# A change to a kernel

A Trainium2 kernel in raw Bass. Each change is traced through the code before it is run; then its result is given, and at the end why.

## The inputs

From the reference program:

~~~python
kernel_name = 'mk_seq_preln_d2_jaxref_r8_b1bc8b'
~~~

The reference program's inputs, by name, type and shape:

~~~text
L0_attn_x: float32 [8, 256, 128]
L0_attn_Wqkv: float32 [128, 384]
L0_attn_Wproj: float32 [128, 128]
L0_attn_cascade_w: float32 [15]
L0_ffn_w1_w: float32 [512, 128]
L0_ffn_w1_s: float32 [512]
L0_ffn_w2_w: float32 [512, 128]
L0_ffn_w2_s: float32 [512]
L0_ffn_h1_w: float32 [512, 512]
L0_ffn_h1_s: float32 [512]
L0_ffn_h2_w: float32 [512, 512]
L0_ffn_h2_s: float32 [512]
L0_ffn_w3_w: float32 [128, 512]
L0_ffn_w3_s: float32 [128]
L1_attn_W_q: float32 [128, 128]
L1_attn_W_k: float32 [128, 128]
L1_attn_W_v: float32 [128, 128]
L1_attn_W_o: float32 [128, 128]
L1_attn_R: float32 [8, 16]
L1_ffn_gate_w: float32 [128, 8]
L1_ffn_gate_b: float32 [8]
L1_ffn_w1: float32 [8, 128, 512]
L1_ffn_w3: float32 [8, 128, 512]
L1_ffn_w2: float32 [8, 512, 128]
~~~

## The kernel

This version passes the check below. Parts that the changes do not touch are left out, as marked.

~~~python
from contextlib import ExitStack
import numpy as np
import concourse.bass as bass
from concourse import mybir
ALU = mybir.AluOpType
ACT = mybir.ActivationFunctionType
F32 = mybir.dt.float32
BF16 = mybir.dt.bfloat16
I32 = mybir.dt.int32
AX = mybir.AxisListType
P = 128
B, T, D = 8, 256, 128
TB = T // P
# ... lines 14 to 36 left out
def layer_norm(nc, r, turn):
    tag = f"ln{turn}"
    centred, squared, var_ready, root_ready, dve_step, normed, turned = r.norm_sems
    with ExitStack() as ctx:
# ... lines 41 to 48 left out
        def _(dve):
            dve.wait_ge(r.x_loaded, 16)
            nc.vector.tensor_reduce(total, r.x[:], AX.X, ALU.add).then_inc(dve_step, 1)
            dve.wait_ge(dve_step, 8 * turn + 1)
            nc.vector.tensor_scalar(mean, total, 1.0 / D, None, ALU.mult).then_inc(dve_step, 1)
            dve.wait_ge(dve_step, 8 * turn + 2)
            nc.vector.tensor_tensor(r.xn[:], r.x[:], wide(mean), ALU.subtract).then_inc(centred, 1)
            dve.wait_ge(squared, turn + 1)
            nc.vector.tensor_reduce(ss, sq[:], AX.X, ALU.add).then_inc(dve_step, 1)
            dve.wait_ge(dve_step, 8 * turn + 3)
            nc.vector.tensor_scalar(var, ss, 1.0 / D, EPS, ALU.mult, ALU.add).then_inc(var_ready, 1)
            dve.wait_ge(root_ready, turn + 1)
            nc.vector.reciprocal(rec, root).then_inc(dve_step, 1)
            dve.wait_ge(dve_step, 8 * turn + 4)
            nc.vector.tensor_tensor(t1, rec, rec, ALU.mult).then_inc(dve_step, 1)
            dve.wait_ge(dve_step, 8 * turn + 5)
            nc.vector.tensor_tensor(t2, t1, var, ALU.mult).then_inc(dve_step, 1)
            dve.wait_ge(dve_step, 8 * turn + 6)
            nc.vector.tensor_scalar(t1, t2, -0.5, 1.5, ALU.mult, ALU.add).then_inc(dve_step, 1)
            dve.wait_ge(dve_step, 8 * turn + 7)
            nc.vector.tensor_tensor(t2, rec, t1, ALU.mult).then_inc(dve_step, 1)
            dve.wait_ge(dve_step, 8 * turn + 8)
# ... lines 71 to 75 left out
        def _(act):
            act.wait_ge(centred, turn + 1)
            nc.scalar.activation(sq[:], r.xn[:], ACT.Square).then_inc(squared, 1)
            act.wait_ge(var_ready, turn + 1)
            nc.scalar.activation(root, var, ACT.Sqrt).then_inc(root_ready, 1)
            for c in range(NCH):
                act.wait_ge(turned, NCH * turn + c + 1)
                nc.scalar.activation(r.xnT[:, c * CH:(c + 1) * CH], tp[:, c, :], ACT.Copy)
        @block.tensor
        def _(pe):
            pe.wait_ge(r.ident_ready, 16 * 3)
            for c in range(NCH):
                pe.wait_ge(normed, NCH * turn + c + 1)
# ... lines 89 to 220 left out
def cascade_attention(nc, r):
    with ExitStack() as ctx:
# ... lines 223 to 277 left out
        def _(pe):
# ... lines 279 to 302 left out
            def turn(hh, i):
                b = i % B
                n = hh * 2 * B + i
                t = pt[:, b % 2, :]
                pe.wait_ge(exped, 2 * n + 5)
                pe.wait_ge(copied, n + 1)
                nc.tensor.transpose(t[:, 0:P], prob[:, b, 0, 0:P], r.ident[:])
                nc.tensor.transpose(t[:, P:2 * P], prob[:, b, 1, 0:P], r.ident[:])
                nc.tensor.transpose(t[:, 2 * P:3 * P], prob[:, b, 1, P:T], r.ident[:]).then_inc(turned, 1)
# ... lines 312 to 324 left out
            rounds(pe, (0, scores), (TURN_LAG, turn), (WEIGH_LAG, weigh))
# ... lines 326 to 550 left out
                    act.wait_ge(up, n * 2 * HT + k + 1)
                    act.wait_ge(mult, n * 2 * HT + k + 1)
                    nc.scalar.activation(gate[:, k % 2, :], pg[:, k % 2, :], ACT.Silu).then_inc(gated, 1)
        @block.vector
        def _(dve):
            def wide(s):
                return s.unsqueeze(2).broadcast_to((P, NB, E))
            count = [0]
            def link(ins):
                count[0] += 1
                ins.then_inc(step, 1)
                dve.wait_ge(step, count[0])
            dve.wait_ge(r.moe_w_loaded, 16 * 5)
            dve.wait_ge(logits_ready, 1)
            link(nc.vector.tensor_tensor(logit[:], pl[:, 0:NB * E].rearrange("p (n e) -> p n e", e=E),
                                         r.gate_b[:].unsqueeze(1).broadcast_to((P, NB, E)), ALU.add))
            link(nc.vector.tensor_reduce(top, logit[:], AX.X, ALU.max))
            link(nc.vector.tensor_tensor(logit[:], logit[:], wide(top), ALU.subtract))
            dve.wait_ge(exped, 1)
            link(nc.vector.tensor_reduce(total, prob[:, :, 0:E], AX.X, ALU.add))
            link(nc.vector.reciprocal(rtotal, total))
            link(nc.vector.tensor_tensor(prob[:, :, 0:E], prob[:, :, 0:E], wide(rtotal), ALU.mult))
            link(nc.vector.memset(prob[:, :, E:2 * E], -1.0))
            for n in range(NB):
                ins = nc.vector.max(best[:, n, :], prob[:, n, 0:E])
            link(ins)
            link(nc.vector.memset(seek[:], -1.0))
            link(nc.vector.tensor_copy(seek[:, :, 0:2], best[:, :, 0:2]))
            for n in range(NB):
                ins = nc.vector.match_replace(rest[:, n, :], seek[:, n, :], prob[:, n, :], -2.0)
            link(ins)
            link(nc.vector.tensor_tensor(picked[:], rest[:, :, 0:E], prob[:, :, 0:E], ALU.not_equal))
            link(nc.vector.tensor_tensor(pair, best[:, :, 0], best[:, :, 1], ALU.add))
            link(nc.vector.reciprocal(rtotal, pair))
            link(nc.vector.tensor_tensor(comb[:], prob[:, :, 0:E], wide(rtotal), ALU.mult))
            link(nc.vector.tensor_tensor(comb[:], comb[:], picked[:], ALU.mult))
            nc.vector.memset(small[:, 3, 0:1], 0.0).then_inc(mult, 2)
            nc.vector.memset(small[:, 3, 1:2], 0.0).then_inc(used, 2)
            nc.vector.memset(small[:, 3, 2:3], 0.0).then_inc(added, 1)
            with dve.Fori(0, NCH) as c:
                def add_expert(e):
                    dve.wait_ge(used, (c * E + e) * HT + HT + 2)
                    for j in range(BPC):
                        own = r.x[:, bass.ds(c * BPC + j, 1), :].rearrange("p o d -> p (o d)")
                        weight = comb[:, bass.ds(c * BPC + j, 1), e:e + 1].rearrange("p o d -> p (o d)")
                        nc.vector.scalar_tensor_tensor(own, po[:, j, 0:P], weight, own,
                                                       ALU.mult, ALU.add).then_inc(added, 1)
                for e in range(E):
                    u0 = (c * E + e) * HT
                    for f in range(HT):
                        dve.wait_ge(gated, u0 + f + 1)
                        dve.wait_ge(used, u0 + f + 1)
                        nc.vector.tensor_tensor(hid[:, f % 2, :], pu[:, f % 2, :], gate[:, f % 2, :],
                                                ALU.mult).then_inc(mult, 1)
                        if e and f == 0:
                            add_expert(e - 1)
                add_expert(E - 1)
        @block.sync
        def _(sp):
            for c in range(NCH):
                sp.wait_ge(added, (c + 1) * E * BPC + 1)
                sp.dma_start(out_dram.rearrange("b (a p) d -> p (b a) d", p=P)[:, c * BPC:(c + 1) * BPC, :],
                             r.x[:, c * BPC:(c + 1) * BPC, :]).then_inc(stored, 16)
            sp.wait_ge(stored, 16 * NCH)
def hash_bits(nc, r):
    with ExitStack() as ctx:
        def sem(name):
            return ctx.enter_context(nc.semaphore(f"hb_{name}"))
        bits = ctx.enter_context(nc.sbuf_tensor("hb_bits", [P, TB, H, 2, BITS], BF16))
        rows = ctx.enter_context(nc.sbuf_tensor("hb_rows", [P, H * BITS], F32))
        ph = ctx.enter_context(nc.psum_tensor("hb_ph", [P, TB, CH], F32))
        pt = ctx.enter_context(nc.psum_tensor("hb_pt", [P, TB, 2 * NG, P], BF16))
        cleared, hash_loaded, hashed, signed, turned, spread = (
            sem("cleared"), sem("hash_loaded"), sem("hashed"), sem("signed"), sem("turned"), sem("spread"))
        block = ctx.enter_context(nc.Block())
        @block.sync
        def _(sp):
            sp.wait_ge(cleared, 1)
            for h in range(H):
                sp.dma_start(rows[h * HD:(h + 1) * HD, h * BITS:(h + 1) * BITS], r.hash_dram).then_inc(hash_loaded, 16)
# ... lines 631 to 641 stand in the diff
                    for g in range(NG):
                        last = nc.tensor.transpose(pt[:, tb, g, :],
# ... lines 644 to 649 stand in the diff
            nc.vector.memset(r.start[:, 0:1], 0.0).then_inc(signed, 2 * TB)
            nc.vector.memset(r.start[:, 1:2], 0.0).then_inc(spread, 3 * TB)
            with dve.Fori(0, B) as b:
                for tb in range(TB):
                    dve.wait_ge(hashed, b * TB + tb + 1)
                    dve.wait_ge(spread, b * 3 * TB + 3 * tb + 3)
                    src = ph[:, tb, 0:H * BITS].rearrange("p (h i) -> p h i", i=BITS)
                    nc.vector.tensor_scalar(bits[:, tb, :, 0, :], src, 0.0, None, ALU.is_gt).then_inc(signed, 1)
                    nc.vector.tensor_scalar(bits[:, tb, :, 1, :], src, 0.0, None, ALU.is_le).then_inc(signed, 1)
        @block.scalar
        def _(act):
            with act.Fori(0, B) as b:
                for tb in range(TB):
                    act.wait_ge(signed, b * 2 * TB + 2 * tb + 2 + 2 * TB)
                    own = r.bits[:, bass.ds(b * TB + tb, 1), :, :, :].rearrange("p o h e i -> p (o h) e i")
                    for e in range(2):
                        nc.scalar.activation(own[:, :, e, :], bits[:, tb, :, 1 - e, :], ACT.Copy).then_inc(spread, 1)
                    act.wait_ge(turned, b * TB + tb + 1)
                    dst = r.bitsT[:, bass.ds(b, 1), :, tb * P:(tb + 1) * P].rearrange("p o g t -> p (o g) t")
                    nc.scalar.activation(dst, pt[:, tb, 0:NG, :], ACT.Copy).then_inc(spread, 1)
def k_means(nc, r, a):
    with ExitStack() as ctx:
        def sb(name, shape, dt=F32):
            return ctx.enter_context(nc.sbuf_tensor(f"km_{name}", shape, dt))
        def sem(name):
            return ctx.enter_context(nc.semaphore(f"km_{name}"))
        steps = ITERS + 1
        SPREAD_LAG, FAR_LAG, ROUND_LAG, LABEL_LAG = 1, 2, 2, 4
        DB = 4
        def batches(engine, *stages):
            for t in range(B):
                for lag, stage in stages:
                    if t >= lag:
                        stage(t - lag, t - lag)
            with engine.Fori(1, steps) as it:
                for t in range(B):
                    for lag, stage in stages:
                        stage(it * B + (t - lag), (t - lag) % B)
            for t in range(max(lag for lag, _ in stages)):
                for lag, stage in stages:
                    if t < lag:
                        stage(steps * B + t - lag, B + t - lag)
        W = HG * C
        ROUND = 384.0
        mean = sb("mean", [P, B, NG, C])
        spread = sb("spread", [P, B, NG, HG, C])
        size = sb("size", [P, 2, NG, C])
        rsize = sb("rsize", [P, 2, NG, C])
        fresh = sb("fresh", [P, 2, NG, C])
        least = sb("least", [P, 2, TB, H])
        dist = sb("dist", [P, DB, TB * H, C])
        pick = sb("pick", [P, TB, C], BF16)
        tie = sb("tie", [P, C])
        ones = sb("ones", [P, 2 * BITS], BF16)
        pd = ctx.enter_context(nc.psum_tensor("km_pd", [P, 2, TB, CH], F32))
        pn = ctx.enter_context(nc.psum_tensor("km_pn", [P, 2, CH], F32))
        pc = ctx.enter_context(nc.psum_tensor("km_pc", [P, 2, CH], F32))
        names = ("loaded cleared labelled counted sized averaged means_ready means_spread far rounded centred told_apart leasts "
                 "inverted").split()
        s = {n: sem(n) for n in names}
        block = ctx.enter_context(nc.Block())
        @block.sync
        def _(sp):
            sp.dma_start(pick[:], a["first_pick"]).then_inc(s["loaded"], 16)
            sp.dma_start(tie[:], a["tie_rows"]).then_inc(s["loaded"], 16)
        @block.tensor
        def _(pe):
            pe.wait_ge(s["cleared"], 4)
            def count(n, b):
                pe.wait_ge(s["labelled"], n + 1)
                pe.wait_ge(s["means_ready"], n + 1)
                for g in range(NG):
                    for j in range(HG):
                        for tb in range(TB):
                            nc.tensor.matmul(pn[32 * j:32 * j + 32, b % 2, g * C:(g + 1) * C],
                                             r.bits[:, TB * b + tb, g * HG + j, :, :].rearrange("p e i -> p (e i)"),
                                             r.label[:, TB * b + tb, g * HG + j, 0:C],
                                             start=(tb == 0), stop=(tb == TB - 1))
                for j in range(HG):
                    for tb in range(TB):
# ... lines 730 to 810 left out
def clusters(nc, r, a):
    with ExitStack() as ctx:
# ... lines 813 to 853 left out
        def _(pe):
# ... lines 855 to 874 left out
            def turn(p):
                b = p // PB
                pe.wait_ge(s["base_ready"], p + 1)
                if p:
                    pe.wait_ge(s["copied"], 3 * p)
                for k in range(2):
                    g = p % PB * 2 + k
                    for t in range(TB):
                        nc.tensor.transpose(pt[:, k * T + t * P:k * T + (t + 1) * P], base[:, k, t * P:(t + 1) * P], r.ident[:])
                        last = nc.tensor.transpose(pto[:, k * T + t * P:k * T + (t + 1) * P],
                                                   r.label[:, b * TB + t, g * HG:(g + 1) * HG, :].rearrange("p h c -> p (h c)"),
                                                   r.ident_b[:])
                last.then_inc(s["turned"], 1)
# ... lines 888 to 911 left out
            for p in range(PAIRS):
# ... lines 913 to 918 left out
                turn(p)
# ... lines 920 to 1467 left out
~~~

## The check

Each version is built for the chip and then run in the instruction-level simulator with its race detector on. The run must end, and the outputs must be finite and agree with the reference within bounds. A version can fail by a data race, a semaphore race, a deadlock, NaN or inf, wrong values, a read of memory that it has not written, or a refusal by the build. The simulator fills memory that was never written with NaN and refuses most reads of bytes that still belong to an earlier tile.

## Change 1, to the kernel above

~~~diff
--- before.py
+++ after.py
@@ -631,11 +631,12 @@
         @block.tensor
         def _(pe):
             pe.wait_ge(hash_loaded, 16 * H)
-            for b in range(B):
+            def hashes(b):
                 for tb in range(TB):
                     pe.wait_ge(signed, b * 2 * TB + 2 * tb + 1)
                     nc.tensor.matmul(ph[:, tb, 0:H * BITS], r.qT[:, (b * TB + tb) * P:(b * TB + tb + 1) * P], rows[:],
                                      start=True, stop=True).then_inc(hashed, 1)
+            def turn(b):
                 for tb in range(TB):
                     pe.wait_ge(signed, b * 2 * TB + 2 * tb + 2 + 2 * TB)
                     pe.wait_ge(spread, b * 3 * TB + 3 * tb + 1)
@@ -644,6 +645,11 @@
                                                    bits[:, tb, g * HG:(g + 1) * HG, :, :].rearrange("p j e i -> p (j e i)"),
                                                    r.ident_b[:])
                     last.then_inc(turned, 1)
+            hashes(0)
+            for b in range(B):
+                if b + 1 < B:
+                    hashes(b + 1)
+                turn(b)
         @block.vector
         def _(dve):
             nc.vector.memset(rows[:], 0.0).then_inc(cleared, 1)
~~~

### Trace

1. The diff, in order.
   - Hunk 1: in `hash_bits`, the tensor engine's `for b in range(B):` becomes `def hashes(b)`. It keeps the two matmuls into `ph[:, tb, ...]`, the wait on `signed` and the increment of `hashed`.
   - Same hunk: the second `tb` loop becomes `def turn(b)`. It holds the waits on `signed` and `spread`, the transposes of `bits` into `pt`, and the increment of `turned`.
   - Hunk 2: a driver issues `hashes(0)`, then for each b `hashes(b + 1)` (if b + 1 < 8) before `turn(b)`.
   - No buffer, shape or threshold is altered; only the queue order on the tensor engine is.

2. Semaphore values, with `TB = 2` and `B = 8`. The vector memsets give `signed` +4 and `spread` +6. Each (b, tb) on the vector engine adds 2 to `signed`: the `is_gt` result brings it to 4b + 2tb + 5, and the `is_le` result to 4b + 2tb + 6. Each (b, tb) on the scalar engine adds 3 to `spread`, reaching 6b + 3tb + 9.

3. Could the new order deadlock? `hashes(0)` needs `signed` at 1 and 3, which the memset covers. `hashes(1)` needs 5 and 7; vector trip 0 supplies them from `hashed` 1 and 2 and `spread` 3 and 6, the latter covered by its memset. `turn(0)` follows and releases the scalar engine, so `spread` reaches 9 and 12. Vector trip 1 needs exactly 9 and 12, plus `hashed` 3 and 4 from `hashes(1)`. `hashes(2)` then needs 9 and 11 from vector trip 1. At the end, `hashes(7)` needs 29 and 31 from vector trip 6, which needs `turn(5)`, already issued; `turn(7)` comes last. Every wait is reachable.

4. Is `bits` safe? The vector engine rewrites `bits[:, tb]` for b + 1 only after `dve.wait_ge(spread, b * 3 * TB + 3 * tb + 3)` evaluated at b + 1. That is 6b + 3tb + 9, the scalar copy out of `pt` for (b, tb), itself behind `turned`. The transposes that read the old bits are therefore finished.

5. Is `pt` safe? `turn(1)`, tb = 0, waits `spread` at 7, which alone is only the first spread copy of trip 0. It also waits `signed` at 10, and that vector result came after the vector engine saw `spread` at 9, the end of the `pt` copy. The order holds through the vector engine, unchanged by the move.

6. Is `ph` safe? One buffer half exists per tb, so `hashes(1)`, tb = 0, overwrites what vector trip 0 reads. That source is read twice: `tensor_scalar(bits[:, tb, :, 0, :], src, 0.0, None, ALU.is_gt)` brings `signed` to 5, and the `ALU.is_le` one brings it to 6. The matmul's wait is `pe.wait_ge(signed, b * 2 * TB + 2 * tb + 1)`, at b = 1 equal to 5. It passes after the first read, with the second possibly in flight or not begun.

7. Did something else order the second read before? In the old order, the wait inside the turn loop of b = 0 asked for `signed` 6 and 8 ahead of the matmuls of b = 1. Those cover both reads of both halves. In the new order `turn(0)` stands behind `hashes(1)`, so those waits come too late.

8. Could another wait cover it? `hashes` has no other wait, and the earlier tensor waits are `hash_loaded` and `signed` at 3 at most. Nothing orders the `is_le` read of `ph[:, 0]` in trip 0 before the matmul of trip 1. For tb = 1 the wait is 7 and the second read ends at 8: the same gap. In a middle trip, `hashes(4)` waits 17 where the read ends at 18, while the preceding `turn(2)` reached only 16. At the end, `hashes(7)` waits 29 where 30 is needed.

9. The Trainium skill's PSUM page says a tensor engine write and a vector read of one bank and quadrant at the same time raise a collision rather than being arbitrated. Here they address the very same bytes, so the gap is both an unordered write after read and a bank conflict.

10. Forecast: the waits still terminate and `bits` and `pt` remain ordered. The matmul of batch b + 1 is unordered against the `is_le` read of batch b in all seven overlapped trips. With the race detector on, that should be reported ahead of any wrong hash value: a data race on `ph`.

Verdict before the run: it fails with a data race (chance of passing: 4 in 100).

### Result

The version failed with a data race.

~~~text
PsumBankConflict: PSUM bank conflict (core 0): PE WRITE(hb_ph) and the earlier DVE READ(hb_ph) both use PSUM bank 0, partitions 0-31, and nothing orders them: the earlier instruction is DVE instruction #793 and engine PE is only synchronized with DVE instructions through #792.
Prior Instruction I-3341 : DVE TensorScalarPtr out=[dt.bfloat16@hb_bits_set+16:[[1024, 128], [32, 16], [1, 16]]] in=[dt.float32@hb_ph_set:[[1024, 128], [1, 256]], 0] op0=AluOpType.is_le reverse0=False op1=AluOpType.bypass reverse1=False apply_transpose=False is_tensor_scalar_addr=False is_scalar_tensor_tensor=False is_tensor_tensor_scan=False negate_second_output=False  update:S[hb_signed]++1
Current Instruction I-3195 :  PE Matmult wait:S[hb_signed]>=5 out=[dt.float32@hb_ph_set:[[1024, 128], [1, 256]]] in=[dt.float32@hb_rows_set:[[256, 128], [1, 256]], dt.float32@qT_set+256:[[2048, 128], [1, 128]]] start_tensor_calc=True stop_tensor_calc=True tile_size=(128, 128) tile_position=(0, 0)  update:S[hb_hashed]++1
~~~

## Trying a fix

Step 6 found this fault. The `is_le` read I-3341, DVE instruction #793, brings `signed` to 6; PE matmul I-3195 waits only for 5, so it is synchronized through #792, the `is_gt` read. Both use `hb_ph` in PSUM bank 0. The wait needs one more count.

~~~diff
--- before.py
+++ after.py
@@ -634,5 +634,5 @@
             def hashes(b):
                 for tb in range(TB):
-                    pe.wait_ge(signed, b * 2 * TB + 2 * tb + 1)
+                    pe.wait_ge(signed, b * 2 * TB + 2 * tb + 2)
                     nc.tensor.matmul(ph[:, tb, 0:H * BITS], r.qT[:, (b * TB + tb) * P:(b * TB + tb + 1) * P], rows[:],
                                      start=True, stop=True).then_inc(hashed, 1)
~~~

The matmuls of batch b + 1 now wait for 4b + 2tb + 6, the count of the second read of that half. For `hashes(0)` the counts are 2 and 4, which the memset supplies. `hashes(2)` needs 10 and 12, which vector trip 1 gives after `turn(0)` has let `spread` reach 9 and 12, so no cycle arises. The small remaining risk is a fault that the first one hid in a left-out part. Chance of passing: 95 in 100.

The patched version passed the check.

The pass confirms the cause and shows no deadlock or second fault in the simulator; the patched version was not run on a chip. The patch cures the fault: the matmul now waits for both reads of its half of `ph`. It keeps `hashes(b + 1)` ahead of `turn(b)` and gives up only the overlap of the matmul with the `is_le` read, which was the race. No other printed wait needs mending.

## Why change 1 failed

A matmul that overwrites a half of `ph` has to wait for the last read of that half, by the counts in the code. Before the change, the `signed` waits of the transposes, ahead of it on the tensor queue, did that for it. By the Trainium skill's PSUM page, a TensorE write and a VectorE read of one bank and quadrant at once raise an error and can corrupt the read, so a chip would be exposed too (not run).

The trace in hindsight. The forecast of the trace was right. Steps 6 to 8 decided it, and they hold: the matmul's own wait falls one count short of the second read, and the waits that covered it were moved behind it. The patched version alters only this wait and passes, which also bears out steps 3 to 5 in the simulator: no deadlock, and `bits` and `pt` stay ordered. No second fault was named.

To carry over. When a producer is moved ahead of another stage on the same queue, check that its own wait, or a wait still ahead of it, covers every read of the buffer it overwrites, because the stage it now precedes may have held the wait for the last read.
